# A change to a kernel

A Trainium2 kernel in raw Bass. Each change is traced through the code before it is run; then its result is given, and at the end why.

## The inputs

The reference program's inputs, by name, type and shape:

~~~text
x: float32 [3125, 128]
src: int32 [103125]
dst: int32 [103125]
edge_attr_64: float32 [103125, 64]
L0_gnn_W1: float32 [128, 128]
L0_gnn_b1: float32 [128]
L0_gnn_W2: float32 [128, 128]
L0_gnn_b2: float32 [128]
L1_gnn_W_in: float32 [128, 128]
L1_gnn_b_in: float32 [128]
L1_gnn_W_out: float32 [128, 128]
L1_gnn_b_out: float32 [128]
L1_gnn_w_ih: float32 [384, 256]
L1_gnn_w_hh: float32 [384, 128]
L1_gnn_b_ih: float32 [384]
L1_gnn_b_hh: float32 [384]
L2_gnn_u: float32 [64, 64]
L2_gnn_w1: float32 [256, 256]
L2_gnn_b1: float32 [256]
L2_gnn_w2: float32 [256, 256]
L2_gnn_b2: float32 [256]
L2_gnn_w3: float32 [256, 128]
L2_gnn_b3: float32 [128]
L3_gnn_Ws0: float32 [128, 256]
L3_gnn_Wn0: float32 [128, 256]
L3_gnn_b0: float32 [256]
L3_gnn_Ws1: float32 [256, 128]
L3_gnn_Wn1: float32 [256, 128]
L3_gnn_b1: float32 [128]
~~~

## The kernel

This version passes the check below. Parts that the changes do not touch are left out, as marked.

~~~python
from contextlib import ExitStack
import concourse.bass as bass
from concourse import mybir
F32 = mybir.dt.float32
F32R = mybir.dt.float32r
BF16 = mybir.dt.bfloat16
FP16 = mybir.dt.float16
U8 = mybir.dt.uint8
I32 = mybir.dt.int32
ALU = mybir.AluOpType
ACT = mybir.ActivationFunctionType
AX = mybir.AxisListType
N = 3125
E = 103125
# ... lines 15 to 31 stand in the diff
SETS = ((0, 6), (6, 4), (10, 6), (16, 3), (19, 6))
# ... lines 33 to 41 stand in the diff
            return ctx.enter_context(nc.sbuf_tensor(name, shape, dt))
        def sem(name):
            return ctx.enter_context(nc.semaphore(name))
        counts = sb("counts", [LO, HI, NP], U8)
        xT = sb("xT", [D, NP], F32)
        eaT = sb("eaT", [D, NP], F32)
        rowb = sb("rowb", [D, NP], F32)
        wa = sb("wa", [D, HI * D], F32)
        wb = sb("wb", [D, HI * D], F32)
        f_hi = sb("f_hi", [LO, HI, D], F32R)
        f_lo = sb("f_lo", [LO, HI, D], F32R)
        stage = sb("stage", [LO, 2 * NP], F32R)
        ident = sb("ident", [128, 128], F32)
        ident_bf = sb("ident_bf", [128, 128], BF16)
# ... lines 56 to 58 left out
        wl1 = sb("wl1", [D, 12 * D], F32)
        wl3 = sb("wl3", [D, 8 * D], F32)
        rows = wb[0:1, 0:2 * D]
        ones_row = wb[0:1, 2 * D:3 * D]
        tmp = sb("tmp", [D, 4, CH], F32)
        dis_col = sb("dis_col", [LO, HI], F32)
# ... lines 65 to 115 stand in the diff
        l2w1x = wl1[:, 0:256]
        l2w1a = wl1[0:DE, 256:512]
        l2w1u = wl1[0:DE, 512:768]
        l2w2 = wl1[:, 768:1280].rearrange("p (k n) -> p k n", k=2)
        l2w3 = wl1[:, 1280:1536].rearrange("p (k n) -> p k n", k=2)
# ... lines 121 to 123 left out
        t_conv = wb[:, HI * D - 13 * (LO + 1):].bitcast(BF16)[:LO, :].rearrange("p (b h d) -> p b h d", b=2, h=13)
        raw = wb[:, 0:11 * D].rearrange("p (w n) -> p w n", w=11)
# ... lines 126 to 128 left out
        one_hot = stage[:, 0:NP]
        node_no = stage[:, NP:2 * NP]
        g_rows = tmp[:LO, 0, 0:2 * D]
        g_rows_r = f_cur[:, 0, :, :].rearrange("p a f -> p (a f)")
        g_idx = small[:LO, 12:13].bitcast(I32)
        g_key_i = small[:LO, 13:14].bitcast(I32)
        g_key = small[:LO, 14:15]
        g_bad = small[:, 6:7]
        g_most = small[:, 8:9]
# ... lines 138 to 146 stand in the diff
            "cnt_made cnt_out cnt_in rowb_made tile_conv tile_t tile_ev_a tile_ev_d f_cur_made rows_used "
# ... lines 148 to 166 stand in the diff
            o, n = 2 * SET_D * CH if u % 2 else (m % 2) * SET_D * CH, SETS[u][1]
            return stage[:, o:o + n * CH].rearrange("p (s n) -> p s n", s=n)
# ... lines 169 to 193 left out
        def general_sources(pool, k, taken, after):
            source, target = GENERAL[k]
            with pool.If(taken):
                for name, value in after:
                    pool.wait_ge(s[name], value)
                nc.gpsimd.iota(node_no, pattern=[[1, NP]], base=0, channel_multiplier=0,
                               allow_small_or_imprecise_dtypes=True).then_inc(s["g_table_made"], 1)
# ... lines 201 to 228 left out
                    nc.vector.tensor_copy(g_key, g_key_i).then_inc(s["g_key_made"], 1)
                    dve.wait_ge(s["g_key_made"], j + (EPP * k + 1))
                    nc.vector.tensor_scalar(one_hot, node_no.bitcast(F32), g_key, None, ALU.is_equal).then_inc(s["g_hot"], 1)
# ... lines 232 to 239 left out
        def general_products(pe, k, taken, after):
# ... lines 241 to 243 left out
            def column(j, first=False, final=False):
# ... lines 245 to 253 left out
                last.then_inc(s["g_used"], 1)
            with pe.If(taken):
                pe.wait_ge(s["g_table_made"], 2 * k + 2)
                for name, value in after:
                    pe.wait_ge(s[name], value)
                column(0, first=True)
                with pe.Fori(1, EPP - 1) as j:
                    column(j)
                column(EPP - 1, final=True)
                pe.wait_ge(s["g_kept"], k + 1)
        def general_done(eng, k, taken):
            with eng.If(taken):
# ... lines 266 to 301 stand in the diff
                         p["L1_gnn_w_ih"].rearrange("(g p) n -> p g n", g=3)).then_inc(s["raw_in"], 16)
            sp.dma_start(raw[:, 8:11, :], p["L1_gnn_w_hh"].rearrange("(g p) n -> p g n", g=3)).then_inc(s["raw_in"], 16)
            sp.wait_ge(s["deg_out"], 16)
            sp.dma_start(dis_col[:, :], deg_d[0:N].rearrange("(h l) -> l h", l=LO)).then_inc(s["deg_in"], 16)
            taken = flag_of(sp)
            with sp.If(taken):
                sp.wait_ge(s["g_kept"], 1)
                sp.dma_start(deg_d.rearrange("(a n) -> a n", a=1), eaT[DE:DE + 1, :]).then_inc(s["deg_again"], 16)
                sp.wait_ge(s["deg_again"], 16)
                sp.dma_start(dis_col[:, :], deg_d[0:N].rearrange("(h l) -> l h", l=LO)).then_inc(s["deg_again"], 16)
# ... lines 312 to 320 left out
            sp.dma_start(l2w1a, p["L2_gnn_w1"][D:D + DE, :]).then_inc(s["l2w_in"], 16)
            sp.dma_start(l2w1u, p["L2_gnn_w1"][D + DE:256, :]).then_inc(s["l2w_in"], 16)
# ... lines 323 to 325 left out
            for i, (g, n) in enumerate(GROUPS):
                sp.wait_ge(s["out_kept"], i + 1)
                sp.dma_start(out_v[:, g:g + n, :], wb[:LO, :].rearrange("p (h f) -> p h f", h=HI)[:, g:g + n, :]).then_inc(s["out_done"], 16)
# ... lines 329 to 334 stand in the diff
            pool.wait_ge(s["pool_w"], 2)
            pool.wait_ge(s["center_made"], 1)
            for m in (ident, ident_bf):
                nc.gpsimd.affine_select(out=m[:, :], in_=m[:, :], compare_op=ALU.not_equal, fill=1.0, base=0,
                                        pattern=[[-1, 128]], channel_multiplier=1).then_inc(s["const_made"], 1)
            nc.gpsimd.affine_select(out=center_w[:, :], in_=center_w[:, :], compare_op=ALU.not_equal, fill=1.0 - 1.0 / D, base=0,
# ... lines 341 to 366 stand in the diff
                general_sources(pool, 1 + q, taken, [("sum_kept", NC * (q + 1)), ("row_counted", NC * (q + 1) + 1), ("f_hi_made", NGR * (q + 1)), ("f_lo_made", NGR * (q + 1))])
# ... lines 368 to 372 left out
            def current(n, h, j):
                pool.wait_ge(s["rows_used"], n)
                for part, f in enumerate((f_hi, f_lo)):
                    tile = f[:, bass.ds(j, 1), :] if not isinstance(j, int) else f[:, j:j + 1, :]
                    last = nc.gpsimd.tensor_copy(f_cur[:, h, part:part + 1, :], tile)
                last.then_inc(s["f_cur_made"], 1)
            for half in range(2):
                current(HI * half + (2 if half else 1), 0, 0)
                with pool.Fori(0, HI // 2) as t:
# ... lines 382 to 384 left out
            for k in (4, 5):
                general_sources(pool, k, taken, [("tsum_kept", 3), ("g_kept", k)])
            for q in (3, 4):
                general_sources(pool, 3 + q, taken, [("sum_kept", NC * (q + 1)), ("f_hi_made", NGR * (q + 2)), ("f_lo_made", NGR * (q + 2))])
        @block.scalar
# ... lines 390 to 395 stand in the diff
            col_load(C_BHH, p["L1_gnn_b_hh"], 3)
# ... lines 397 to 400 left out
            col_load(C_L3B1, p["L3_gnn_b1"], 1)
# ... lines 402 to 436 stand in the diff
            for g in range(3):
                n = 4 if g < 2 else 3
                act.wait_ge(s["raw_t"], g + 1)
                nc.scalar.activation(wl1[:, 4 * g * D:(4 * g + n) * D], bank[g][:, 0:n * D], ACT.Copy).then_inc(s["raw_kept"], 1)
            act.wait_ge(s["in_ready"], 1)
            nc.scalar.activation(dis_tmp[:, :], in_inv[:, :], ACT.Sqrt).then_inc(s["sqrt_made"], 1)
            xn = wa[:LO, :].rearrange("p (h f) -> p h f", h=HI)
            for i, (g, n) in enumerate(GROUPS):
                act.wait_ge(s["nodes_made"], i + 1)
                nc.scalar.activation(f_hi[:, g:g + n, :], xn[:, g:g + n, :], ACT.Copy).then_inc(s["f_hi_made"], 1)
            def keep_row(i):
                for k, (g, n) in enumerate(GROUPS):
                    act.wait_ge(s["row_made"], NGR * i + k + 1)
                    nc.scalar.activation(rowb[:, g * LO:(g + n) * LO], bank[4 + k % 4][:, 0:n * LO], ACT.Copy).then_inc(s["row_kept"], 1)
# ... lines 451 to 531 left out
            for st, c in [(0, 0)] + [(st, c + 1 - st) for c in range(NC) for st in (0, 1) if c + 1 - st < NC]:
                for done, kept, bcol in ((("l2_h1", "l2_b1", C_L2BU), ("l2_h2", "l2_b2", C_L2B2))[st],):
# ... lines 534 to 536 left out
                    for m in range(2):
                        last = nc.scalar.activation(l2_hidden(st, c, m), bank[4 * st + m if st else 2 * (c % 2) + m][:, 0:CH], ACT.Identity,
                                                    bias=cols[:, bcol + m:bcol + m + 1])
# ... lines 540 to 544 left out
            for c in range(NC):
                act.wait_ge(s["l3_h"], c + 1)
                for m in range(2):
                    last = nc.scalar.activation((wb, eaT)[m][:, chunk(c)], bank[2 * (c % 2) + m][:, 0:CH], ACT.Relu,
                                                bias=cols[:, C_L3B0 + m:C_L3B0 + m + 1])
# ... lines 550 to 553 left out
            for i, (g, n) in enumerate(GROUPS):
                act.wait_ge(s["out_t"], i + 1)
                nc.scalar.activation(wb[:LO, g * D:(g + n) * D], bank[4 + i % 4][:LO, 0:n * D], ACT.Copy).then_inc(s["out_kept"], 1)
        @block.vector
# ... lines 558 to 603 stand in the diff
            nc.vector.tensor_reduce(g_most[:LO, :], dis_col[:, :], AX.X, ALU.max).then_inc(s["dve_w"], 1)
            dve.wait_ge(s["dve_w"], landed.next())
            nc.vector.tensor_scalar(g_most[:LO, :], g_most[:LO, :], 255.0, None, ALU.is_gt).then_inc(s["dve_w"], 1)
            dve.wait_ge(s["dve_w"], landed.next())
            nc.vector.tensor_tensor(g_any[:LO, :], g_most[:LO, :], g_bad[:LO, :], ALU.max).then_inc(s["flag_part"], 1)
            dve.wait_ge(s["flag_made"], 1)
            nc.vector.tensor_scalar(g_flag, bank[3][0:1, 0:1], 0.0, None, ALU.is_gt).then_inc(s["flag_made"], 1)
            taken = flag_of(dve)
            general_one_hots(dve, 0, taken, lambda c: nc.vector.tensor_copy(eaT[0:DE + 1, chunk(c)], bank[c][0:DE + 1, 0:CH]))
            with dve.If(taken):
                dve.wait_ge(s["deg_again"], 32)
            nc.vector.tensor_scalar(in_inv[:, :], dis_col[:, :], 1.0, None, ALU.max).then_inc(s["dve_w"], 1)
            dve.wait_ge(s["dve_w"], landed.next())
            nc.vector.reciprocal(in_inv[:, :], in_inv[:, :]).then_inc(s["in_ready"], 1)
            nc.vector.tensor_scalar(dis_col[:, :], dis_col[:, :], 1.0, None, ALU.min).then_inc(s["dve_w"], 1)
            dve.wait_ge(s["dve_w"], landed.next())
            dve.wait_ge(s["sqrt_made"], 1)
            nc.vector.tensor_tensor(dis_col[:, :], dis_col[:, :], dis_tmp[:, :], ALU.mult).then_inc(s["dis_ready"], 1)
# ... lines 622 to 624 left out
            for i, (g, n) in enumerate(GROUPS):
                nc.vector.tensor_tensor(xn[:, g:g + n, :], xn[:, g:g + n, :],
                                        dis_col[:, g:g + n].rearrange("p (h a) -> p h a", a=1).to_broadcast([LO, n, D]),
                                        ALU.mult).then_inc(s["nodes_made"], 1)
            def conv(q, pair, off, u):
                m = off * 3 + u // 2
                dve.wait_ge(s["set_d_used"], pair * 6 + (24 * q + m + 1))
                nc.vector.tensor_copy(set_buffer(u, m), counts[:, SETS[u][0]:sum(SETS[u]), chunk(pair * 2 + off)]).then_inc(s["set_d_ready"], 1)
# ... lines 633 to 639 stand in the diff
                nc.vector.tensor_tensor(f_lo[:, g:g + n, :], xn[:, g:g + n, :], f_hi[:, g:g + n, :].bitcast(F32),
                                        ALU.subtract).then_inc(s["f_lo_made"], 1)
            def neighbour_sum(q, dest):
                def keep(pair, off):
                    dve.wait_ge(s["set_d_used"], pair * 6 + (24 * q + 3 * off + 3 + 2))
                    c = pair * 2 + off
                    nc.vector.tensor_tensor(dest[:, chunk(c)], bank[off][:, 0:CH], rowb[:, chunk(c)], ALU.mult).then_inc(s["sum_kept"], 1)
# ... lines 647 to 663 left out
            def norm(i):
# ... lines 665 to 667 left out
                def scale(k):
# ... lines 669 to 695 left out
            nc.vector.tensor_tensor(cols[:, C_BR:C_BZ + 1], cols[:, C_BIH:C_BIH + 2], cols[:, C_BHH:C_BHH + 2], ALU.add).then_inc(s["dve_w"], 1)
# ... lines 697 to 702 left out
            nc.vector.tensor_scalar(out_inv[:, :], out_inv[:, :], 1.0, None, ALU.max).then_inc(s["dve_w"], 1)
# ... lines 704 to 754 left out
                nc.vector.scalar_tensor_tensor(tmp[:, 2, :], bank[4 * k + 3][:, 0:CH], cols[:, C_BHH + 2:C_BHH + 3], tmp[:, 0, :], ALU.add, ALU.mult).then_inc(s["dve_w"], 1)
# ... lines 756 to 759 left out
                nc.vector.tensor_tensor(tmp[:, 0, :], xT[:, chunk(c)], tmp[:, 3, :], ALU.subtract).then_inc(s["dve_w"], 1)
                dve.wait_ge(s["dve_w"], landed.next())
                nc.vector.tensor_tensor(tmp[:, 0, :], tmp[:, 0, :], tmp[:, 1, :], ALU.mult).then_inc(s["dve_w"], 1)
                dve.wait_ge(s["dve_w"], landed.next())
                nc.vector.tensor_tensor(tmp[:, 0, :], tmp[:, 0, :], tmp[:, 3, :], ALU.add).then_inc(s["dve_w"], 1)
# ... lines 765 to 793 left out
            for c in range(NC):
                dve.wait_ge(s["l3_y"], c + 1)
                nc.vector.scalar_tensor_tensor(wa[:, chunk(c)], bank[2 + c % 2][:, 0:CH], cols[:, C_L3B1:C_L3B1 + 1], wa[:, chunk(c)],
                                               ALU.add, ALU.add).then_inc(s["dve_w"], 1)
                dve.wait_ge(s["dve_w"], landed.next())
                nc.vector.tensor_tensor(wa[:, chunk(c)], wa[:, chunk(c)], xT[:, chunk(c)], ALU.add).then_inc(s["y_made"], 1)
            norm(3)
# ... lines 801 to 830 stand in the diff
            for i, (g, n) in enumerate(GROUPS):
# ... lines 832 to 836 left out
            pe.wait_ge(s["flag_part"], 2)
            mm(bank[3][0:1, 0:1], g_any[:LO, :], mean_w[:LO, 0:1], start=True, stop=True).then_inc(s["flag_made"], 1)
            pe.wait_ge(s["raw_in"], 64)
            pe.wait_ge(s["const_made"], 6)
# ... lines 841 to 951 left out
            def transpose_group(half, j, par, g):
# ... lines 953 to 956 left out
                flat = bank[4 + g][:, :].bitcast(BF16)
# ... lines 958 to 1097 left out
~~~

## The check

Each version is built for the chip and then run in the instruction-level simulator with its race detector on. The run must end, and the outputs must be finite and agree with the reference within bounds. A version can fail by a data race, a semaphore race, a deadlock, NaN or inf, wrong values, a read of memory that it has not written, or a refusal by the build. The simulator fills memory that was never written with NaN and refuses most reads of bytes that still belong to an earlier tile.

## Change 1, to the kernel above

~~~diff
--- before.py
+++ after.py
@@ -15,17 +15,32 @@
 D = 128
 DE = 64
 LO, HI = 125, 25
-W = 19
-NB = -(-N // W)
-K = W * HI
-KP = K + 1
-TC = 6
-CAP = TC * 128
-RING = 3
+BW = 5
+NBK = N // BW
+BK = BW * HI
+GB = 10
+NGP = -(-NBK // GB)
+UNITS = [(g, i, n) for g in range(NGP) for i, n in ((0, 4), (4, 3), (7, 3)) if g * GB + i + n <= NBK] + [(NGP - 1, 4, 1)]
+NU = len(UNITS)
+UB = 5
+QL = 125
+NQ = NBK // QL
+SLOTS = 256
+EW = 25
+NE = N // EW
+TE = 8
+ECAP = TE * 128
+RE = 6
 EPP = E // LO
 GE = 33
 NG = E // GE
 GP = EPP // GE
+TROWS = NG + 1
+BULK = 16 * 194
+DIRECT = (E - SLOTS) // GE + 1
+TAIL = E - GE * DIRECT
+TAILP = GE * (TROWS - DIRECT - 1) + SLOTS
+FAR = 4000
 CH = 392
 NC = 8
 NP = CH * NC
@@ -33,9 +48,9 @@
 SET_D, SET_A = 6, 4
 THALF = ((0, 3), (12, 4))
 TROW = 4 * LO + 4
-NS = NB + 3
+NS = NBK + 1
 EPS = 1e-5
-assert LO * HI == N and EPP * LO == E and GP * GE == EPP and NB % RING == 0 and NB * W <= NP
+assert LO * HI == N and EPP * LO == E and GP * GE == EPP and NBK * BW == N and NQ * QL == NBK and NE * EW == N and NGP * 2 - 1 == NE
 def gnn_program(nc, x, src, dst, edge_attr, p, out):
     with ExitStack() as ctx:
         def sb(name, shape, dt):
@@ -65,51 +80,56 @@
         in_inv = sb("in_inv", [LO, HI], F32)
         out_inv = sb("out_inv", [LO, HI], F32)
         small = sb("small", [D, 16], F32)
-        starts_sb = tmp[0:1, 3, 0:NS].bitcast(I32)
         ones_bf = small[:, 11:12].bitcast(BF16)[:, 0:1]
         row_junk = tmp[:LO, :, :].rearrange("p a b -> p (a b)").bitcast(U8)[:, 0:NP]
         f_cur = sb("f_cur", [LO, 2, 2, D], F32R)
         dis_tmp = tmp[:LO, 3, 0:HI]
         bank = [ctx.enter_context(nc.psum_tensor(f"bank{i}", [128, 512], F32)) for i in range(8)]
         feat_d = nc.dram_tensor("feat_d", [N, 2 * D], F32).ap()
-        edges_d = nc.dram_tensor("edges_d", [E, 3], F32).ap()
         deg_d = nc.dram_tensor("deg_d", [NP], F32).ap()
-        e_lists = rowb[:LO, 0:3 * EPP].rearrange("p (e c) -> p e c", c=3)
-        wb_i = wb[:, :].bitcast(I32)
-        src_i = wb_i[:LO, 0:EPP]
-        dst_i = wb_i[:LO, EPP:2 * EPP]
-        hi_i = wb_i[:LO, 2 * EPP:3 * EPP]
-        dst_next = eaT[:LO, 0:EPP].bitcast(I32)
-        unsorted = eaT[:LO, EPP:2 * EPP]
-        before = xT[:, :].bitcast(BF16)[:LO, 0:GP * NS].rearrange("p (g b) -> p g b", g=GP)
-        block_dst = tmp[:LO, 1, 0:NS]
-        starts_f = tmp[0:1, 2, 0:NS]
-        spans = tmp[0:1, 2, NS:2 * NS]
-        ends_f = tmp[0:1, 0, 0:NS]
+        lists_d = nc.dram_tensor("lists_d", [TROWS, 2 * SLOTS], I32).ap()
+        tail_d = nc.dram_tensor("tail_d", [2, TAILP], I32).ap()
+        free = counts[:, :, :].rearrange("p a b -> p (a b)")
+        before = free[:, 0:GP * NS * 2].bitcast(BF16).rearrange("p (g b) -> p g b", g=GP)
+        at_free = GP * NS * 2 + 700
+        block_no = free[:, at_free:at_free + NS * 2].bitcast(FP16)
+        last_dst = free[:, at_free + 2000:at_free + 2000 + GP * 4].bitcast(F32)
+        unsorted = free[:, at_free + 4000:at_free + 4000 + EPP * 4].bitcast(F32)
+        dst_i = free[:, at_free + 8000:at_free + 8000 + EPP * 4].bitcast(I32)
+        dst_next = free[:, at_free + 12000:at_free + 12000 + EPP * 4].bitcast(I32)
+        lists_i = f_hi[:, :, :].rearrange("p a b -> p (a b)").bitcast(I32)[:, 0:NQ * 2 * SLOTS]
+        list_at = 1800
+        hi_i = eaT[:LO, list_at:list_at + SLOTS].bitcast(I32)
+        dst_25 = eaT[:LO, list_at + SLOTS:list_at + 2 * SLOTS]
+        list_bf = eaT[:LO, list_at + 2 * SLOTS:list_at + 4 * SLOTS].bitcast(BF16).rearrange("p (q k s) -> p q k s", q=2, k=2)
+        edge_at = list_at + 4 * SLOTS
+        starts_f = eaT[0:1, edge_at:edge_at + NE + 1]
+        ends_f = eaT[0:1, edge_at + 128:edge_at + 128 + NE + 1]
+        spans = ends_f
+        far_row = eaT[0:1, 600:600 + 2 * SLOTS].bitcast(I32)
         xT_bf = xT[:, :].bitcast(BF16)
         rowb_bf = rowb[:, :].bitcast(BF16)
-        oh_key = [xT_bf[:, 0:TC * KP], xT_bf[:, TC * KP:2 * TC * KP], rowb_bf[:, 0:TC * KP]]
-        oh_key = [v.rearrange("p (j k) -> p j k", j=TC) for v in oh_key]
-        q0 = TC * KP
-        oh_lo = [rowb_bf[:, q0 + r * TC * LO:q0 + (r + 1) * TC * LO].rearrange("p (l j) -> p l j", j=TC)
-                 for r in range(RING)]
-        at = [0]
+        tmp_f = tmp[:, :, :].rearrange("p a b -> p (a b)")
+        nl, nk = GB * 128 * 2, GB * BK * 2
+        oh_lo = [xT_bf[:, r * nl:(r + 1) * nl].rearrange("p (b l j) -> p b l j", l=128, j=2) for r in range(2)]
+        oh_key = [rowb_bf[:, r * nk:(r + 1) * nk].rearrange("p (b k j) -> p b k j", k=BK, j=2) for r in range(2)]
+        key_list = rowb_bf[:, 2 * nk:2 * nk + 2 * NBK].rearrange("p (b j) -> p b j", j=2)
+        nh = 2 * TE * EW
+        oh_dst = [tmp_f[:, r * nh:(r + 1) * nh].rearrange("p (j w) -> p j w", w=EW) for r in range(2)]
+        lo_list = tmp_f[:, 2 * nh:2 * nh + NBK].bitcast(BF16).rearrange("p (b j) -> p b j", j=2)
+        at = [nl]
         def carve(n):
             at[0] += n
-            return at[0] - n
-        def wb32(n):
-            a = carve(n)
-            return wb[:, a:a + n]
-        ea_in = [wb32(TC * 66).rearrange("p (j f) -> p j f", j=TC)[:, :, 0:DE + 1] for _ in range(RING)]
-        e_in = [wb32(TC * 3).rearrange("p (j c) -> p j c", j=TC) for _ in range(RING)]
-        oh_dst = [wb32(TC * W).rearrange("p (j w) -> p j w", j=TC) for _ in range(RING)]
-        rel = [wb32(TC * 2).rearrange("p (j c) -> p j c", j=TC) for _ in range(RING)]
-        lo_16 = [wb32(TC // 2).bitcast(FP16) for _ in range(RING)]
-        iota_k = wb32(KP // 2).bitcast(FP16)
-        iota_l = wb32(TC * LO // 2).bitcast(FP16).rearrange("p (l j) -> p l j", j=TC)
-        iota_w = wb32(W)
-        distance = tmp[:, 0, 0:KP // 2].bitcast(BF16)
-        base_k = wb32(NB + RING)
+            return xT[:, at[0] - n:at[0]]
+        iota_l = carve(128).bitcast(BF16).rearrange("p (l j) -> p l j", j=2)
+        iota_w = wl1[:, 0:2 * TE * EW].rearrange("p (j w) -> p j w", w=EW)
+        dst_e = carve(RE * TE).bitcast(I32).rearrange("p (r j) -> p r j", r=RE)
+        starts_i = carve(NE + 1)[0:1, :].bitcast(I32)
+        key_base = carve(NQ)
+        past_block = carve(NQ)
+        crowded = carve(NQ)
+        list_idx = carve(NQ).bitcast(I32)
+        ea_in = [wb[:, r * TE * 66:(r + 1) * TE * 66].rearrange("p (j f) -> p j f", j=TE) for r in range(RE)]
         w_order = ["win", "wout"] + [f"wih{i}" for i in range(6)] + [f"whh{i}" for i in range(3)]
         wt = {n: wl1[:, i * D:(i + 1) * D] for i, n in enumerate(w_order)}
         wt["L0_gnn_W1"], wt["L0_gnn_W2"] = wl3[:, 0:D], wl3[:, D:2 * D]
@@ -138,9 +158,9 @@
         g_any = small[:, 9:10]
         g_flag = small[0:1, 15:16].bitcast(I32)
         s = {n: sem(n) for n in (
-            "edges_in x_in w_in const_made lists_made lists_out ranges_made ranges_out ranges_in "
-            "starts_made starts_out starts_in pool_w dve_w act_w pe_w slots_clean "
-            "onehots_made block_summed counts_kept ea_kept small_made "
+            "edges_in x_in w_in const_made far_made tail_out table_out last_made "
+            "starts_made idx_made pool_w dve_w act_w slots_clean "
+            "list_made list_t list_kept lo_hot key_hot dst_hot unit_made unit_kept ea_made ea_kept "
             "deg_out deg_in raw_in raw_t raw_kept xt_made xt_kept dis_made f_hi_made f_lo_made nodes_made "
             "set_d_ready set_d_used set_a_ready set_a_used sum_kept "
             "fm_done fm_kept fm_more ln_cent ln_sq ln_var ln_sd ln_rsd ln_row ln_rowk ln_kept row_made row_kept dis_ready in_ready out_ready row_counted pads_made center_made y_made "
@@ -148,19 +168,26 @@
             "tsum_kept gates_done gate_r gate_z gate_t gate_n gate_y "
             "l2w_in l2_bias l2_h1 l2_a1 l2_h2 l2_a2 l2_y l3_h l3_hk l3_y out_t out_kept out_done pad_made "
             "ones_made rows_in l3w_in rowb_in2 l2_b1 l2_b2 src_part bu_made wl1_free "
-            "flag_part flag_made g_table_made g_key_made g_hot g_used g_kept deg_again g_idx_seen before_made before_summed next_in sqrt_made last_hot_made distance_made"
+            "flag_part flag_made g_table_made g_key_made g_hot g_used g_kept deg_again g_idx_seen before_made before_summed next_in sqrt_made"
         ).split()}
         g_loaded = [sem(f"g_loaded{k}") for k in range(8)]
         g_rounded = [sem(f"g_rounded{k}") for k in range(8)]
         g_rows_in = [sem(f"g_rows_in{k}") for k in range(8)]
-        e_ready = [sem(f"e_ready{r}") for r in range(RING)]
-        ea_ready = [sem(f"ea_ready{r}") for r in range(RING)]
+        list_in = [sem(f"list_in{q}") for q in range(NQ)]
+        dst_ready = [sem(f"dst_ready{r}") for r in range(RE)]
+        ea_ready = [sem(f"ea_ready{r}") for r in range(RE)]
         class Count:
             def __init__(self):
                 self.n = 0
             def next(self):
                 self.n += 1
                 return self.n
+        def units_until(g):
+            return sum(1 for u in UNITS if u[0] <= g)
+        def blocks_of(g):
+            return min(GB, NBK - g * GB)
+        def edge_blocks(g):
+            return [e for e in (2 * g, 2 * g + 1) if e < NE]
         def chunk(c):
             return slice(c * CH, (c + 1) * CH) if isinstance(c, int) else bass.ds(c * CH, CH)
         def set_buffer(u, m):
@@ -266,36 +293,33 @@
                 eng.wait_ge(s["g_kept"], k + 1)
         @block.sync
         def _(sp):
-            sp.dma_start(src_i, src.rearrange("(p e) -> p e", p=LO)).then_inc(s["edges_in"], 16)
-            sp.dma_start(dst_i, dst.rearrange("(p e) -> p e", p=LO)).then_inc(s["edges_in"], 16)
-            sp.dma_start(dst_next[0:LO - 1, :], dst[1:E - EPP + 1].rearrange("(p e) -> p e", p=LO - 1)).then_inc(s["next_in"], 16)
-            sp.dma_start(dst_next[LO - 1:LO, 0:EPP - 1], dst[E - EPP + 1:E].rearrange("(p e) -> p e", p=1)).then_inc(s["next_in"], 16)
-            sp.dma_start(dst_next[LO - 1:LO, EPP - 1:EPP], dst[E - 1:E].rearrange("(p e) -> p e", p=1)).then_inc(s["next_in"], 16)
-            sp.wait_ge(s["lists_made"], 1)
-            sp.dma_start(edges_d.rearrange("(p e) c -> p (e c)", p=LO), rowb[:LO, 0:3 * EPP]).then_inc(s["lists_out"], 16)
+            sp.dma_start(dst_i[0:112, :], dst[0:112 * EPP].rearrange("(p e) -> p e", e=EPP)).then_inc(s["edges_in"], 16)
+            sp.dma_start(dst_i[112:LO, :], dst[112 * EPP:E].rearrange("(p e) -> p e", e=EPP)).then_inc(s["edges_in"], 16)
+            for k, ids in enumerate((dst, src)):
+                for g0, g1 in ((0, BULK), (BULK, DIRECT)):
+                    sp.dma_start(lists_d[g0:g1, k * SLOTS:(k + 1) * SLOTS],
+                                 bass.AP(ids.tensor, GE * g0, ap=[[GE, g1 - g0], [1, SLOTS]])).then_inc(s["table_out"], 16)
+            sp.wait_ge(s["starts_made"], 1)
+            sp.wait_ge(s["slots_clean"], 1)
+            def edge_load(e, r, used=None):
+                first = sp.value_load(starts_i[0:1, e:e + 1] if isinstance(e, int) else starts_i[0:1, bass.ds(e, 1)], min_val=0, max_val=E - ECAP)
+                if used is not None:
+                    sp.wait_ge(s["ea_made"], used)
+                sp.dma_start(ea_in[r][:, :, 0:DE], edge_attr[bass.ds(first, ECAP), :].rearrange("(p j) c -> p j c", j=TE)).then_inc(ea_ready[r], 16)
+                sp.dma_start(dst_e[:, r, :], dst[bass.ds(first, ECAP)].rearrange("(p j) -> p j", j=TE)).then_inc(dst_ready[r], 16)
+            for e in range(RE):
+                edge_load(e, e)
             sp.dma_start(wa[:LO, :].rearrange("p (h f) -> p h f", h=HI), x.rearrange("(h l) f -> l h f", l=LO)).then_inc(s["x_in"], 16)
-            sp.wait_ge(s["starts_made"], 1)
-            sp.wait_ge(s["lists_out"], 16)
-            sp.wait_ge(s["slots_clean"], 1)
-            for b in range(RING):
-                first = sp.value_load(starts_sb[0:1, b:b + 1], min_val=0, max_val=E - CAP)
-                sp.dma_start(e_in[b], edges_d[bass.ds(first, CAP), :].rearrange("(p j) c -> p j c", j=TC)).then_inc(e_ready[b], 16)
-                sp.dma_start(ea_in[b][:, :, 0:DE], edge_attr[bass.ds(first, CAP), :].rearrange("(p j) c -> p j c", j=TC)).then_inc(ea_ready[b], 16)
-            with sp.Fori(0, NB // RING) as t:
-                for r in range(RING):
-                    b = t * RING + r
-                    first = sp.value_load(starts_sb[0:1, bass.ds(b + RING, 1)], min_val=0, max_val=E - CAP)
-                    sp.wait_ge(s["small_made"], b + 1)
-                    sp.dma_start(e_in[r], edges_d[bass.ds(first, CAP), :].rearrange("(p j) c -> p j c", j=TC)).then_inc(e_ready[r], 16)
-                    sp.wait_ge(s["block_summed"], b + (RING + 1))
-                    sp.dma_start(ea_in[r][:, :, 0:DE], edge_attr[bass.ds(first, CAP), :].rearrange("(p j) c -> p j c", j=TC)).then_inc(ea_ready[r], 16)
-            for r in range(RING):
-                sp.wait_ge(e_ready[r], (NB // RING + 1) * 16)
-                sp.wait_ge(ea_ready[r], (NB // RING + 1) * 16)
-            sp.wait_ge(s["ea_kept"], NB + RING)
+            with sp.Fori(0, NE // RE - 1) as t:
+                for r in range(RE):
+                    b = t * RE + r
+                    edge_load(b + RE, r, b + 1)
+            for e in range(NE // RE * RE, NE):
+                edge_load(e, e % RE, e - RE + 1)
+            sp.wait_ge(s["ea_kept"], NGP)
             sp.dma_start(deg_d.rearrange("(a n) -> a n", a=1), eaT[DE:DE + 1, :]).then_inc(s["deg_out"], 16)
-            sp.wait_ge(s["counts_kept"], NB)
-            sp.wait_ge(s["block_summed"], NB + RING)
+            sp.wait_ge(s["unit_kept"], NU)
+            sp.wait_ge(s["ea_made"], NE)
             sp.dma_start(raw[:, 0, :], p["L1_gnn_W_in"]).then_inc(s["raw_in"], 16)
             sp.dma_start(raw[:, 1, :], p["L1_gnn_W_out"]).then_inc(s["raw_in"], 16)
             sp.dma_start(raw[:, 2:8, :].rearrange("p (g c) n -> p g (c n)", g=3),
@@ -329,6 +353,9 @@
             sp.wait_ge(s["out_done"], 16 * NGR)
         @block.gpsimd
         def _(pool):
+            nc.gpsimd.memset(far_row, FAR).then_inc(s["far_made"], 1)
+            nc.gpsimd.iota(block_no, pattern=[[1, NS]], base=0, channel_multiplier=0,
+                           allow_small_or_imprecise_dtypes=True).then_inc(s["const_made"], 1)
             nc.gpsimd.memset(ident[:, :], 0.0).then_inc(s["pool_w"], 1)
             nc.gpsimd.memset(ident_bf[:, :], 0.0).then_inc(s["pool_w"], 1)
             nc.gpsimd.memset(center_w[:, :], -1.0 / D).then_inc(s["center_made"], 1)
@@ -341,26 +368,26 @@
                                     pattern=[[-1, 128]], channel_multiplier=1).then_inc(s["center_made"], 1)
             nc.gpsimd.memset(mean_w[:, :], 1.0 / D).then_inc(s["const_made"], 1)
             nc.gpsimd.memset(cols[:, C_EPS:C_EPS + 1], EPS).then_inc(s["const_made"], 1)
-            nc.gpsimd.iota(block_dst, pattern=[[W, NS]], base=0, channel_multiplier=0,
-                           allow_small_or_imprecise_dtypes=True).then_inc(s["const_made"], 1)
             nc.gpsimd.memset(ones_bf, 1.0).then_inc(s["const_made"], 1)
-            nc.gpsimd.memset(counts[:, :, NB * W:NP], 0).then_inc(s["pad_made"], 1)
-            nc.gpsimd.memset(eaT[:, NB * W:NP], 0.0).then_inc(s["pad_made"], 1)
-            pool.wait_ge(s["lists_made"], 1)
-            pool.wait_ge(s["lists_out"], 16)
-            pool.wait_ge(s["flag_part"], 1)
-            nc.gpsimd.iota(iota_k, pattern=[[1, KP]], base=0, channel_multiplier=0,
+            nc.gpsimd.memset(eaT[:, N:NP], 0.0).then_inc(s["pad_made"], 1)
+            nc.gpsimd.iota(iota_l, pattern=[[1, 128], [0, 2]], base=0, channel_multiplier=0,
                            allow_small_or_imprecise_dtypes=True)
-            nc.gpsimd.iota(iota_l, pattern=[[1, LO], [0, TC]], base=0, channel_multiplier=0,
+            nc.gpsimd.iota(iota_w, pattern=[[EW, 2], [0, TE], [1, EW]], base=0, channel_multiplier=0,
                            allow_small_or_imprecise_dtypes=True)
-            nc.gpsimd.iota(iota_w, pattern=[[HI, W]], base=0, channel_multiplier=0,
+            nc.gpsimd.iota(key_base, pattern=[[-QL * BK, NQ]], base=0, channel_multiplier=-BK,
                            allow_small_or_imprecise_dtypes=True)
-            nc.gpsimd.iota(base_k, pattern=[[-K, NB + RING]], base=0, channel_multiplier=0,
+            nc.gpsimd.iota(past_block, pattern=[[QL * BW, NQ]], base=BW, channel_multiplier=BW,
                            allow_small_or_imprecise_dtypes=True)
-            for r in range(RING):
+            for r in range(RE):
                 last = nc.gpsimd.memset(ea_in[r][:, :, DE:DE + 1], 1.0)
             last.then_inc(s["slots_clean"], 1)
-            pool.wait_ge(s["slots_clean"], 1)
+            pool.wait_ge(s["table_out"], 6 * 16)
+            for q in range(NQ):
+                pool.wait_ge(s["idx_made"], q + 1)
+                nc.gpsimd.indirect_dma_start(lists_i[:, q * 2 * SLOTS:(q + 1) * 2 * SLOTS], None, lists_d,
+                                             bass.IndirectOffsetOnAxis(list_idx[:QL, q:q + 1], 0)).then_inc(list_in[q], 16)
+            pool.wait_ge(s["flag_part"], 1)
+            nc.gpsimd.memset(counts[:, :, N:NP], 0).then_inc(s["pad_made"], 1)
             taken = flag_of(pool)
             general_sources(pool, 0, taken, [("raw_kept", 3), ("xt_kept", NGR)])
             for q in range(2):
@@ -390,6 +417,19 @@
         def _(act):
             def col_load(c, ap, n):
                 act.dma_start(cols[0:ap.shape[0] // n, c:c + n], ap.rearrange("(k p) -> p k", k=n)).then_inc(s["w_in"], 16)
+            for k, ids in enumerate((dst, src)):
+                act.dma_start(tail_d[k, 0:TAIL], ids[E - TAIL:E]).then_inc(s["tail_out"], 16)
+            act.wait_ge(s["far_made"], 1)
+            act.dma_start(tail_d[0, TAIL:TAILP], far_row[0, 0:TAILP - TAIL]).then_inc(s["tail_out"], 16)
+            act.dma_start(tail_d[1, TAIL:TAILP], far_row[0, 0:TAILP - TAIL]).then_inc(s["tail_out"], 16)
+            act.dma_start(dst_next[0:112, :], dst[1:112 * EPP + 1].rearrange("(p e) -> p e", e=EPP)).then_inc(s["next_in"], 16)
+            act.dma_start(dst_next[112:LO - 1, :], dst[112 * EPP + 1:E - EPP + 1].rearrange("(p e) -> p e", e=EPP)).then_inc(s["next_in"], 16)
+            act.dma_start(dst_next[LO - 1:LO, 0:EPP - 1], dst[E - EPP + 1:E].rearrange("(p e) -> p e", p=1)).then_inc(s["next_in"], 16)
+            act.dma_start(dst_next[LO - 1:LO, EPP - 1:EPP], dst[E - 1:E].rearrange("(p e) -> p e", p=1)).then_inc(s["next_in"], 16)
+            act.wait_ge(s["tail_out"], 64)
+            for k in range(2):
+                act.dma_start(lists_d[DIRECT:TROWS, k * SLOTS:(k + 1) * SLOTS],
+                              bass.AP(tail_d.tensor, k * TAILP, ap=[[GE, TROWS - DIRECT], [1, SLOTS]])).then_inc(s["table_out"], 16)
             col_load(C_B1, p["L0_gnn_b1"], 1)
             col_load(C_B2, p["L0_gnn_b2"], 1)
             col_load(C_BIH, p["L1_gnn_b_ih"], 3)
@@ -402,35 +442,30 @@
             act.dma_start(cols[0:DE, C_U:C_U + 1], p["L2_gnn_u"][0:1, :].rearrange("a f -> f a")).then_inc(s["w_in"], 16)
             act.dma_start(wt["L0_gnn_W1"], p["L0_gnn_W1"]).then_inc(s["w_in"], 16)
             act.dma_start(wt["L0_gnn_W2"], p["L0_gnn_W2"]).then_inc(s["w_in"], 16)
-            act.nop().then_inc(s["ea_kept"], RING)
             act.wait_ge(s["const_made"], 6)
             nc.scalar.activation(small[:, 10:11], mean_w[:, :], ACT.Copy).then_inc(s["act_w"], 1)
+            def keep_lists(q):
+                for k, kept in enumerate((lo_list, key_list)):
+                    act.wait_ge(s["list_t"], 2 * q + 2)
+                    nc.scalar.activation(kept[:, q * QL:(q + 1) * QL, :],
+                                         bank[7][:, :].bitcast(BF16)[:, k * 256:(k + 1) * 256].rearrange("p (j c) -> p c j", j=2)[:, 0:QL, :],
+                                         ACT.Copy).then_inc(s["list_kept"], 1)
+            keep_lists(0)
+            act.wait_ge(s["pad_made"], 1)
+            for g in range(NGP):
+                for u, (ug, i, n) in enumerate(UNITS):
+                    if ug != g:
+                        continue
+                    act.wait_ge(s["unit_made"], u + 1)
+                    d0 = (g * GB + i) * BW
+                    nc.scalar.activation(counts[:, :, d0:d0 + n * BW],
+                                         bank[u % UB][:LO, 0:n * BK].rearrange("p (d h) -> p h d", h=HI), ACT.Copy).then_inc(s["unit_kept"], 1)
+                if 1 <= g + 1 < NQ:
+                    keep_lists(g + 1)
+                ne = len(edge_blocks(g))
+                act.wait_ge(s["ea_made"], 2 * g + ne)
+                nc.scalar.activation(eaT[0:DE + 1, 2 * g * EW:(2 * g + ne) * EW], bank[5 + g % 2][0:DE + 1, 0:ne * EW], ACT.Copy).then_inc(s["ea_kept"], 1)
             act.wait_ge(s["pad_made"], 2)
-            act.wait_ge(s["starts_made"], 1)
-            act.wait_ge(s["slots_clean"], 1)
-            def relative(b, r, turn):
-                act.wait_ge(e_ready[r], turn)
-                nc.scalar.activation(rel[r], e_in[r][:, :, 0:2], ACT.Identity, bias=base_k[:, b:b + 1] if isinstance(b, int) else base_k[:, bass.ds(b, 1)])
-                nc.scalar.activation(lo_16[r], e_in[r][:, :, 2], ACT.Copy).then_inc(s["small_made"], 1)
-            def last_hot(b, r):
-                act.wait_ge(s["small_made"], b + 1)
-                act.wait_ge(s["last_hot_made"], b + 1)
-                nc.scalar.activation(distance, iota_k, ACT.Abs, bias=rel[r][:, TC - 1, 0:1], scale=-1.0).then_inc(s["distance_made"], 1)
-                act.wait_ge(s["distance_made"], b + 1)
-                nc.scalar.activation(oh_key[r][:, TC - 1, :], distance, ACT.Relu, bias=1.0, scale=-1.0).then_inc(s["last_hot_made"], 1)
-            act.nop().then_inc(s["last_hot_made"], 1)
-            for r in range(RING):
-                relative(r, r, 16)
-                last_hot(r, r)
-            with act.Fori(0, NB // RING) as t:
-                for r in range(RING):
-                    b = t * RING + r
-                    act.wait_ge(s["block_summed"], b + (RING + 1))
-                    relative(b + RING, r, t * 16 + 32)
-                    nc.scalar.activation(counts[:, :, bass.ds(b * W, W)],
-                                         bank[r][:LO, 0:K].rearrange("p (d h) -> p h d", h=HI), ACT.Copy).then_inc(s["counts_kept"], 1)
-                    nc.scalar.activation(eaT[0:DE + 1, bass.ds(b * W, W)], bank[RING + r][0:DE + 1, 0:W], ACT.Copy).then_inc(s["ea_kept"], 1)
-                    last_hot(b + RING, r)
             for i, (g, n) in enumerate(GROUPS):
                 act.wait_ge(s["xt_made"], i + 1)
                 nc.scalar.activation(xT[:, g * LO:(g + n) * LO], bank[4 + i % 4][:, 0:n * LO], ACT.Copy).then_inc(s["xt_kept"], 1)
@@ -558,46 +593,82 @@
         def _(dve):
             landed = Count()
             dve.wait_ge(s["edges_in"], 32)
-            dve.wait_ge(s["const_made"], 6)
-            g_last = dst_i.rearrange("p (g e) -> p g e", e=GE)[:, :, GE - 1:GE]
-            nc.vector.tensor_tensor(before, g_last.to_broadcast([LO, GP, NS]),
-                                    block_dst.rearrange("p (a b) -> p a b", a=1).to_broadcast([LO, GP, NS]), ALU.is_lt).then_inc(s["before_made"], 1)
-            nc.vector.tensor_scalar(hi_i, src_i, -float(LO // 2), 1.0 / LO, ALU.add, ALU.mult).then_inc(s["dve_w"], 1)
+            dve.wait_ge(s["const_made"], 1)
+            g_last = dst_i.rearrange("p (g e) -> p g e", e=GE)[:, :, GE - 1]
+            nc.vector.tensor_scalar(last_dst, g_last, 0.5, 1.0 / BW, ALU.add, ALU.mult).then_inc(s["last_made"], 1)
+            dve.wait_ge(s["last_made"], 1)
+            for g in range(GP):
+                nc.vector.tensor_scalar(before[:, g, :], block_no, last_dst[:, g:g + 1], None, ALU.is_gt).then_inc(s["before_made"], 1)
+            dve.wait_ge(s["before_summed"], 1)
+            for q in range(NQ):
+                nc.vector.tensor_copy(list_idx[:QL, q:q + 1], bank[q][:QL, 0:1]).then_inc(s["idx_made"], 1)
+            nc.vector.tensor_scalar(starts_f, bank[5][0:1, 0:NE + 1], float(GE), float(E - ECAP), ALU.mult, ALU.min).then_inc(s["dve_w"], 1)
+            nc.vector.tensor_scalar(ends_f, bank[5][0:1, 0:NE + 1], 1.0, float(NG), ALU.add, ALU.min).then_inc(s["dve_w"], 1)
+            landed.next()
+            dve.wait_ge(s["dve_w"], landed.n)
+            nc.vector.tensor_copy(starts_i, starts_f).then_inc(s["starts_made"], 1)
             dve.wait_ge(s["dve_w"], landed.next())
-            nc.vector.scalar_tensor_tensor(e_lists[:, :, 2], hi_i, -float(LO), src_i, ALU.mult, ALU.add).then_inc(s["dve_w"], 1)
+            nc.vector.scalar_tensor_tensor(spans[:, 1:NE + 1], ends_f[:, 1:NE + 1], float(GE), starts_f[:, 0:NE], ALU.mult, ALU.subtract).then_inc(s["dve_w"], 1)
             dve.wait_ge(s["dve_w"], landed.next())
-            nc.vector.scalar_tensor_tensor(e_lists[:, :, 0], dst_i, float(HI), hi_i, ALU.mult, ALU.add).then_inc(s["dve_w"], 1)
-            dve.wait_ge(s["dve_w"], landed.next())
-            nc.vector.tensor_scalar(e_lists[:, :, 1], dst_i, float(HI), None, ALU.mult).then_inc(s["lists_made"], 1)
-            dve.wait_ge(s["before_summed"], 1)
-            nc.vector.tensor_scalar(starts_f, bank[7][0:1, 0:NS], float(GE), float(E - CAP), ALU.mult, ALU.min).then_inc(s["dve_w"], 1)
-            nc.vector.tensor_scalar(ends_f, bank[7][0:1, 0:NS], 1.0, float(NG), ALU.add, ALU.min).then_inc(s["dve_w"], 1)
+            nc.vector.tensor_reduce(g_most[0:1, :], spans[:, 1:NE + 1], AX.X, ALU.max).then_inc(s["dve_w"], 1)
             landed.next()
-            dve.wait_ge(s["dve_w"], landed.next())
-            nc.vector.tensor_copy(starts_sb, starts_f).then_inc(s["starts_made"], 1)
-            nc.vector.scalar_tensor_tensor(spans[:, 0:NB], ends_f[:, 1:NB + 1], float(GE), starts_f[:, 0:NB], ALU.mult, ALU.subtract).then_inc(s["dve_w"], 1)
-            dve.wait_ge(s["dve_w"], landed.next())
-            nc.vector.tensor_reduce(g_most[0:1, :], spans[:, 0:NB], AX.X, ALU.max).then_inc(s["dve_w"], 1)
-            dve.wait_ge(s["next_in"], 48)
+            dve.wait_ge(s["next_in"], 64)
             nc.vector.tensor_tensor(unsorted, dst_i, dst_next, ALU.is_gt).then_inc(s["dve_w"], 1)
-            landed.next()
             dve.wait_ge(s["dve_w"], landed.next())
             nc.vector.tensor_reduce(g_bad[:LO, :], unsorted, AX.X, ALU.max).then_inc(s["dve_w"], 1)
             dve.wait_ge(s["dve_w"], landed.next())
-            nc.vector.scalar_tensor_tensor(g_bad[0:1, :], g_most[0:1, :], float(CAP), g_bad[0:1, :], ALU.is_gt, ALU.max).then_inc(s["flag_part"], 1)
+            nc.vector.scalar_tensor_tensor(g_bad[0:1, :], g_most[0:1, :], float(ECAP), g_bad[0:1, :], ALU.is_gt, ALU.max).then_inc(s["dve_w"], 1)
+            landed.next()
+            def make_lists(q):
+                l_dst = lists_i[:, q * 2 * SLOTS:(2 * q + 1) * SLOTS]
+                l_src = lists_i[:, (2 * q + 1) * SLOTS:(2 * q + 2) * SLOTS]
+                dve.wait_ge(list_in[q], 16)
+                nc.vector.tensor_scalar(hi_i, l_src, -float(LO // 2), 1.0 / LO, ALU.add, ALU.mult).then_inc(s["dve_w"], 1)
+                nc.vector.tensor_scalar(dst_25, l_dst, float(HI), key_base[:LO, q:q + 1], ALU.mult, ALU.add).then_inc(s["dve_w"], 1)
+                if q >= 2:
+                    dve.wait_ge(s["list_t"], 2 * q - 2)
+                landed.next()
+                dve.wait_ge(s["dve_w"], landed.n)
+                nc.vector.scalar_tensor_tensor(list_bf[:, q % 2, 0, :], hi_i, -float(LO), l_src, ALU.mult, ALU.add).then_inc(s["list_made"], 1)
+                dve.wait_ge(s["dve_w"], landed.next())
+                nc.vector.tensor_tensor(list_bf[:, q % 2, 1, :], dst_25, hi_i, ALU.add).then_inc(s["list_made"], 1)
+                dve.wait_ge(s["list_made"], 2 * q + 2)
             dve.wait_ge(s["slots_clean"], 1)
-            with dve.Fori(0, NB // RING) as t:
-                for r in range(RING):
-                    b = t * RING + r
-                    dve.wait_ge(s["small_made"], b + 1)
-                    dve.wait_ge(s["block_summed"], b + 1)
-                    nc.vector.tensor_tensor(oh_lo[r], iota_l,
-                                            lo_16[r].rearrange("p (a j) -> p a j", a=1).to_broadcast([128, LO, TC]), ALU.is_equal)
-                    nc.vector.tensor_tensor(oh_dst[r], iota_w.rearrange("p (a w) -> p a w", a=1).to_broadcast([128, TC, W]),
-                                            rel[r][:, :, 1:2].to_broadcast([128, TC, W]), ALU.is_equal)
-                    for j in range(TC - 1):
-                        last = nc.vector.tensor_scalar(oh_key[r][:, j, :], iota_k, rel[r][:, j, 0:1], None, ALU.is_equal)
-                    last.then_inc(s["onehots_made"], 1)
+            make_lists(0)
+            for g in range(NGP):
+                r, n = g % 2, blocks_of(g)
+                b0 = g * GB
+                dve.wait_ge(s["list_kept"], 2 * ((b0 + n - 1) // QL) + 2)
+                if g >= 2:
+                    dve.wait_ge(s["unit_made"], units_until(g - 2))
+                nc.vector.tensor_tensor(oh_lo[r][:, 0:n, :, :], iota_l.rearrange("p (a l) j -> p a l j", a=1).to_broadcast([128, n, 128, 2]),
+                                        lo_list[:, b0:b0 + n, :].rearrange("p b (a j) -> p b a j", a=1).to_broadcast([128, n, 128, 2]),
+                                        ALU.is_equal).then_inc(s["lo_hot"], 1)
+                nc.vector.tensor_tensor(oh_key[r][:, 0:n, :, :], iota_l.rearrange("p (a l) j -> p a l j", a=1)[:, :, 0:BK, :].to_broadcast([128, n, BK, 2]),
+                                        key_list[:, b0:b0 + n, :].rearrange("p b (a j) -> p b a j", a=1).to_broadcast([128, n, BK, 2]),
+                                        ALU.is_equal).then_inc(s["key_hot"], 1)
+                if 1 <= g + 1 < NQ:
+                    make_lists(g + 1)
+                if g == NQ:
+                    nc.vector.tensor_tensor(crowded[:QL, :], lists_i.rearrange("p (q s) -> p q s", q=NQ)[:, :, SLOTS - 1], past_block[:QL, :],
+                                            ALU.is_lt).then_inc(s["dve_w"], 1)
+                    dve.wait_ge(s["dve_w"], landed.next())
+                    nc.vector.tensor_reduce(g_most[:LO, :], crowded[:QL, :], AX.X, ALU.max).then_inc(s["dve_w"], 1)
+                    dve.wait_ge(s["dve_w"], landed.next())
+                    nc.vector.tensor_tensor(g_bad[:LO, :], g_bad[:LO, :], g_most[:LO, :], ALU.max).then_inc(s["flag_part"], 1)
+                es = edge_blocks(g)
+                ne = len(es)
+                for e in es:
+                    dve.wait_ge(dst_ready[e % RE], 16 * (e // RE + 1))
+                if g >= 2:
+                    dve.wait_ge(s["ea_made"], 2 * g - 2)
+                r0 = es[0] % RE
+                nc.vector.scalar_tensor_tensor(oh_dst[r][:, 0:ne * TE, :],
+                                               dst_e[:, r0:r0 + ne, :].rearrange("p e (j a) -> p (e j) a", a=1).to_broadcast([128, ne * TE, EW]), -float(2 * g * EW),
+                                               iota_w[:, 0:ne * TE, :],
+                                               ALU.add, ALU.is_equal).then_inc(s["dst_hot"], 1)
+            dve.wait_ge(s["ea_made"], NE)
+            dve.wait_ge(s["unit_made"], NU)
             nc.vector.memset(rowb[:, N:NP], 0.0).then_inc(s["pads_made"], 1)
             nc.vector.memset(xT[:, N:NP], 0.0).then_inc(s["pads_made"], 1)
             dve.wait_ge(s["deg_in"], 16)
@@ -633,7 +704,8 @@
             def first_sets(q):
                 conv(q, 0, 0, 0)
                 conv(q, 0, 0, 2)
-            dve.wait_ge(s["counts_kept"], NB)
+            dve.wait_ge(s["unit_kept"], NU)
+            dve.wait_ge(s["pad_made"], 2)
             first_sets(0)
             for i, (g, n) in enumerate(GROUPS):
                 dve.wait_ge(s["f_hi_made"], i + 1)
@@ -801,30 +873,53 @@
         @block.tensor
         def _(pe):
             mm = nc.tensor.matmul
-            pe.wait_ge(s["before_made"], 1)
-            for g in range(GP):
-                last = mm(bank[7][0:1, 0:NS], ones_bf[:LO, :], before[:, g, :], start=(g == 0), stop=(g == GP - 1))
-            last.then_inc(s["before_summed"], 1)
-            pe.nop().then_inc(s["block_summed"], RING)
-            pe.nop().then_inc(s["onehots_made"], RING)
             pe.nop().then_inc(s["set_d_used"], 2)
             pe.nop().then_inc(s["set_a_used"], 1)
             pe.nop().then_inc(s["rows_used"], 2)
-            with pe.Fori(0, NB // RING) as t:
-                for r in range(RING):
-                    b = t * RING + r
-                    pe.wait_ge(s["onehots_made"], b + 1 + RING)
-                    pe.wait_ge(s["ea_kept"], b + 1)
-                    for j in range(TC):
-                        if j == TC - 1:
-                            pe.wait_ge(s["last_hot_made"], b + 2)
-                        mm(bank[r][:LO, 0:K], oh_lo[r][:, :, j], oh_key[r][:, j, 0:K], start=(j == 0), stop=(j == TC - 1))
-                    pe.wait_ge(ea_ready[r], t * 16 + 16)
-                    for j in range(TC):
-                        last = mm(bank[RING + r][0:DE + 1, 0:W], ea_in[r][:, j, :], oh_dst[r][:, j, :], start=(j == 0), stop=(j == TC - 1))
-                    last.then_inc(s["block_summed"], 1)
-            pe.wait_ge(s["counts_kept"], NB)
-            pe.wait_ge(s["ea_kept"], NB + RING)
+            pe.wait_ge(s["const_made"], 6)
+            for g in range(GP):
+                pe.wait_ge(s["before_made"], g + 1)
+                first, final = g == 0, g == GP - 1
+                for q in range(NQ):
+                    mm(bank[q][:QL, 0:1], before[:, g, q * QL:(q + 1) * QL], ones_bf[:LO, :], start=first, stop=final)
+                last = mm(bank[5][0:1, 0:NE + 1], ones_bf[:LO, :], before[:, g, 0:NS:BW], start=first, stop=final)
+            last.then_inc(s["before_summed"], 1)
+            def transpose_lists(q):
+                if q:
+                    pe.wait_ge(s["list_kept"], 2 * q)
+                flat = bank[7][:, :].bitcast(BF16)
+                for k in range(2):
+                    pe.wait_ge(s["list_made"], 2 * q + k + 1)
+                    for j in range(2):
+                        last = nc.tensor.transpose(flat[:, (2 * k + j) * 128:(2 * k + j) * 128 + QL], list_bf[:, q % 2, k, j * 128:(j + 1) * 128],
+                                                   ident_bf[:LO, :LO])
+                    last.then_inc(s["list_t"], 1)
+            transpose_lists(0)
+            for g in range(NGP):
+                r = g % 2
+                pe.wait_ge(s["lo_hot"], g + 1)
+                pe.wait_ge(s["key_hot"], g + 1)
+                for u, (ug, i, n) in enumerate(UNITS):
+                    if ug != g:
+                        continue
+                    if u >= UB:
+                        pe.wait_ge(s["unit_kept"], u - UB + 1)
+                    for b in range(n):
+                        for j in range(2):
+                            last = mm(bank[u % UB][:, b * BK:(b + 1) * BK], oh_lo[r][:, i + b, :, j], oh_key[r][:, i + b, :, j], start=(j == 0), stop=(j == 1))
+                    last.then_inc(s["unit_made"], 1)
+                if 1 <= g + 1 < NQ:
+                    transpose_lists(g + 1)
+                pe.wait_ge(s["dst_hot"], g + 1)
+                if g >= 2:
+                    pe.wait_ge(s["ea_kept"], g - 1)
+                for k, e in enumerate(edge_blocks(g)):
+                    pe.wait_ge(ea_ready[e % RE], 16 * (e // RE + 1))
+                    for j in range(TE):
+                        last = mm(bank[5 + r][0:DE + 1, k * EW:(k + 1) * EW], ea_in[e % RE][:, j, 0:DE + 1], oh_dst[r][:, k * TE + j, :], start=(j == 0), stop=(j == TE - 1))
+                    last.then_inc(s["ea_made"], 1)
+            pe.wait_ge(s["unit_kept"], NU)
+            pe.wait_ge(s["ea_kept"], NGP)
             pe.nop().then_inc(s["g_used"], 1)
             pe.wait_ge(s["x_in"], 16)
             xn = wa[:LO, :].rearrange("p (h f) -> p h f", h=HI)
~~~

### Trace

1. Hunks in order. Constants: `BW`, `NBK`, `UNITS`, `SLOTS`, `EW`, `RE` and the rest replace `W`, `K`, `RING`. Buffers: `before`, `block_no`, `last_dst`, `unsorted`, `dst_i`, `dst_next` move into `counts`; `lists_i` into `f_hi`; list scratch and `far_row` into `eaT`; one-hots into `xT`, `rowb`, `tmp`; `iota_w` into `wl1`; `ea_in` into `wb`. DRAM: `lists_d` and `tail_d` replace `edges_d`. Semaphores are renamed. SP loads edges in six slots. Pool gathers lists. ACT builds the tail and keeps units. DVE makes lists and one-hots. PE uses banks 0-4 for units, 5-6 for edge sums, 7 for transposes.

2. Sizes. `NBK`=625, `BK`=125, `NGP`=63, `NE`=125, `NQ`=5. For g=62, 620+4=624 fits and 627 does not, so the extra unit (62,4,1) covers the last block; `NU`=62*3+2=188. A unit has at most 500 fp32, inside one bank. The asserts hold: 63*2-1=125.

3. Does any overlay overflow or overlap? In `counts`, a partition has 25*3136=78400 bytes. `before` takes 25*626*2=31300; `block_no` 32000-33252; `last_dst` 34000-34100; `unsorted` 36000-39300; `dst_i` 40000-43300; `dst_next` 44000-47300.
   `xT`: `oh_lo` takes 2560 words, and the carves end at 2560+128+48+126+20=2882. `rowb`: 5000+1250=6250 of 6272 bf16, so `key_list` ends exactly at word 3125. `tmp`: 800+625=1425 of 1568. `wb`: 6*528=3168 of 3200. `lists_i`: 2560 of 3200. In `eaT`, scratch runs 1800-3078, `far_row` 600-1112, pad 3125-3136. All are disjoint.

4. Table. `DIRECT`=102869//33+1=3118, `TAIL`=231, `TAILP`=487. Row 3117 ends at 102861+256=103117, inside E. Row 3125 begins at tail offset 231 and ends at 487. Four SP and two ACT DMAs make `table_out` 96, which Pool awaits in full. ACT awaits `tail_out` 64 before reading `tail_d`, and `far_made` before reading `far_row`. The Trainium skill's DMA page makes completion semaphores the only ordering between dependent DMAs; each dependent one here has its wait. `far_row[0, 0:TAILP - TAIL]` indexes an SBUF row by an integer, a legal form of slicing.

5. Which increment meets `const_made` 1? Pool issues the `block_no` iota first, then two affine selects, `mean_w`, `cols`, `ones_bf`: six in all. All come from Pool, and the first is the iota, so the wait means what it says. PE waits for 6, covering `ident_bf` and `ones_bf`.

6. Counting. `before[g,b]` is b > (last+0.5)/5, the same as last < 5b, with a margin of 0.1. `before[:, g, 0:NS:BW]` has 126 columns, for `NE`+1. The six accumulations stay open together, but in banks 0-4 and 5, one each, so no `start` clears another's bits. `list_idx` is at most 3125, inside 3126 rows.

7. DVE `dve_w` count. starts 1, ends 2, then waits 1 and 2; spans 3, wait 3; `g_most` 4, not awaited; unsorted 5, wait 5; `g_bad` 6, wait 6; merge 7, counted. `make_lists(0)` gives 8 and 9, waits 8 then 9. At g=5 two more pairs match. Every read-after-write is awaited, as the VectorE page requires. `spans` aliases `ends_f` at identical indices, so the in-place write reads its own element.

8. Keys. key = 25*(dst-5*block)+hi. An earlier dst gives at most -25+24=-1; a later one at least 125, and bf16 rounding above 256 cannot fall back below 125. The far value 4000 gives at least 22000. A full block with its last slot still inside raises `crowded` and takes the general path.

9. Lists through bank 7. Transposes start at bf16 columns 0, 128, 256, 384 with 125 columns. The odd count zeroes column 125, as the PSUM page warns; ACT reads `[:, 0:QL, :]`, so it is unused. `list_bf` slot reuse at q=2 waits `list_t` 2, when q=0 is done; at q=4 it waits 6. PE waits `list_kept` 2q before rewriting the bank. Group 12 holds blocks 120-129 and waits `list_kept` 4; q=1 was kept at g=0.

10. Unit ring. u=5 waits `unit_kept` 1, u=187 waits 183: bank u%5 is free. DVE at g=2 waits `units_until(0)`=3 before rewriting slot 0. Blocks within one bank finish before the next block's `start`, so cleared bits harm nothing. ACT's view `(d h)` matches key 25*d+h.

11. Edge ring. The `Fori` runs t=0..18, e=6..119, with waits 1..114; the tail e=120..124 waits 115..119. Does `ea_made` also protect `dst_e`? PE reaches block b only after `dst_hot` of its group, so DVE has read it. At g=2, r0=4, waits are for slots 4 and 5 at 16; at g=62, e=124 is slot 4, turn 21, wait 336. `oh_dst` waits 2g-2; banks 5/6 wait `ea_kept` g-1. `(dst-50g)` is compared with 25k+w, so edges of the other half do not match.

12. Is there a cycle? DVE, PE and ACT share the order units g, list g+1, edges g. `make_lists(g+1)` needs only Pool's gather, which needs table and indices. ACT needs `pad_made` 1 (Pool's early memset); `pad_made` 2 comes after `flag_part` at g=5, and ACT awaits it only after its loop. No cycle forms.

13. Are scratch bytes overwritten early? Unit copies into `counts` follow `unit_made`, hence `lo_hot`, hence all DVE reads of `unsorted` and `dst_i` and PE's `before_summed`. ACT's edge copy reaches column 600 at g=12, after `tail_out`; column 1800 at g=36, long after `make_lists(4)` at g=3; column 2824 at g=56, after the starts were copied. Pool's pad memset awaits `flag_part`. ACT writes `xT` only after PE passes `unit_kept` 188 and `ea_kept` 63. `raw` overwrites `wb` after `ea_made` 125. `f_hi` is rewritten after `crowded` has read it.

14. Operand legality. `tensor_tensor` for `oh_lo` has three free dims at most, within the three-dimensional patterns. The `iota_w` pattern has 2*8*25=400 elements, equal to its output of 16*25, although with one more dim; the Trainium skill does not say that dims must agree. GpSimd touches no PSUM. Every matmul in the changed lines has bf16 pairs or fp32 pairs.

15. Weighing. No fault was found on the printed lines; left-out lines could hold an old name, but the diff leaves them unchanged. The riskiest access is ACT writing `counts` over `before` and `dst_i`; `act.wait_ge(s["unit_made"], u + 1)` closes it through `lo_hot` and `before_summed`. Remaining doubt lies in the builder's view of `far_row[0, ...]` and the `iota_w` pattern. The forecast is a pass.

Verdict before the run: it passes the check (chance of passing: 77 in 100).

### Result

The version passed the check. It also gave the right result on a Trainium2 chip.

## Why change 1 passed

A near version failed with a data race:

~~~text
PsumBankConflict: PSUM bank conflict (core 0): Activation READ(bank7) and the earlier PE WRITE(bank7) both use PSUM bank 7, partitions 0-31, and nothing orders them: the earlier instruction is PE instruction #154 and engine Activation is only synchronized with PE instructions through #152.
Prior Instruction I-4467 :  PE Matmult out=[dt.bfloat16@bank7_set+384:[[1024, 128], [1, 125]]] in=[dt.bfloat16@ident_bf_set:[[128, 125], [1, 125]], dt.bfloat16@eaT_set+5008:[[6272, 125], [1, 128]]] start_tensor_calc=True stop_tensor_calc=True is_transpose=True tile_size=(128, 128) tile_position=(0, 0)  update:S[list_t]++1
[cut]
~~~

From that version to this one:

~~~diff
--- before.py
+++ after.py
@@ -447,5 +447,5 @@
             def keep_lists(q):
                 for k, kept in enumerate((lo_list, key_list)):
-                    act.wait_ge(s["list_t"], 2 * q + k + 1)
+                    act.wait_ge(s["list_t"], 2 * q + 2)
                     nc.scalar.activation(kept[:, q * QL:(q + 1) * QL, :],
                                          bank[7][:, :].bitcast(BF16)[:, k * 256:(k + 1) * 256].rearrange("p (j c) -> p c j", j=2)[:, 0:QL, :],
~~~

Bank 7 is where the near version broke. PE fills it with four transposes per list, and `list_t` rises after each pair. ACT copies it out in two reads: columns 0 to 255 for `lo_list`, 256 to 511 for `key_list`.

The columns are disjoint, but the PSUM page says accesses by two engines to the same bank and quadrant collide even at disjoint columns. That page and the message give the deciding rule.

In the near version ACT's first read waited for `2 * q + k + 1`, which at q=0, k=0 is 1. That covers only the first pair. The message names PE #154, output offset 384, input offset 5008: the k=1, j=1 transpose at q=0. ACT was synchronized only through #152, the end of the k=0 pair.

Here `act.wait_ge(s["list_t"], 2 * q + 2)` holds both reads until all four transposes are done. In the other direction, `pe.wait_ge(s["list_kept"], 2 * q)` holds the next list's transposes until both copies are done. PE waits on nothing from ACT between the two pairs, so the larger wait adds no cycle.

The trace in hindsight. Step 9 decided it only in part. It checked `QL`, the `list_bf` reuse and PE's wait on `list_kept`, but left untested ACT's wait on `list_t`, the line that keeps the first read off PE's second pair. Step 15 instead named the copies into `counts` as the riskiest access; that closure holds. Step 12 is wrong that `make_lists(g+1)` needs only Pool's gather: from q=2 on it also waits on PE through `dve.wait_ge(s["list_t"], 2 * q - 2)`. That count covers only lists up to q-2, which PE transposes from lists that DVE made earlier, so the conclusion that no cycle forms stands. The pass settles, for the build and the simulator, step 15's doubts about `far_row[0, ...]` and the `iota_w` pattern; the separate chip result shows the kernel right there. Step 15 notes the left-out lines without resting on them.

To carry over. When several producer steps fill one PSUM bank and quadrant and another engine drains it in parts, check that each drain and each write there are ordered one way or the other, even if the columns are disjoint: here the first drain waits for the last write, and the next fill waits for the last drain.
